# A change to a kernel

A Trainium2 kernel in Tile for eight cores. Each change is traced through the code before it is run; then its result is given, and at the end why.

## The inputs

From the reference program:

~~~python
kernel_name = 'mk_adj_preln_d4_adj_r2_586047'
~~~

The reference program's inputs, by name, type and shape, before any split over the cores:

~~~text
x: bfloat16 [4096, 128]
adj: bfloat16 [4096, 4096]
L0_gnn_weight: bfloat16 [128, 128]
L0_gnn_bias: bfloat16 [128]
L1_gnn_W: bfloat16 [128, 128]
L1_gnn_b: bfloat16 [128]
L2_gnn_W_in: bfloat16 [128, 128]
L2_gnn_W_out: bfloat16 [128, 128]
L3_gnn_W1: bfloat16 [128, 128]
L3_gnn_b1: bfloat16 [128]
L3_gnn_W2: bfloat16 [128, 128]
L3_gnn_b2: bfloat16 [128]
~~~

## The kernel

This version passes the check below. Parts that the changes do not touch are left out, as marked.

~~~python
import math
from contextlib import ExitStack
import numpy as np
import concourse.bass as bass
import concourse.tile as tile
from concourse import mybir
F32 = mybir.dt.float32
BF16 = mybir.dt.bfloat16
U32 = mybir.dt.uint32
ALU = mybir.AluOpType
ACT = mybir.ActivationFunctionType
AX = mybir.AxisListType
N_CORES = 8
N = 4096
F = 128
R = N // N_CORES
H = 2
T = 2
KT = N // 128
HR = R // H
# ... lines 21 to 24 left out
SMALL = 1e-3
LN_SHIFT = 36
U16 = mybir.dt.uint16
LNEXP = "natural_log_exp_and_others"
def input_shard_spec():
    return {"x": (("core_a", "core_b", "hbm"), None)}
def kernel(tc, ins, outs):
# ... lines 32 to 35 left out
    V, S, G, PE = nc.vector, nc.scalar, nc.gpsimd, nc.tensor
    with ExitStack() as st:
        st.enter_context(tc.manual_schedule(engines={mybir.EngineType.PE}))
        const = st.enter_context(tc.tile_pool(name="const", bufs=1))
        big = st.enter_context(tc.tile_pool(name="big", bufs=1))
        gat = st.enter_context(tc.tile_pool(name="gat", bufs=1))
        small = st.enter_context(tc.tile_pool(name="small", bufs=1))
        psum_cm = ExitStack()
        ps = psum_cm.enter_context(tc.tile_pool(name="ps", bufs=1, space=bass.MemoryType.PSUM))
        early = ExitStack()
        work = early.enter_context(tc.tile_pool(name="work", bufs=1))
        gearly = early.enter_context(tc.tile_pool(name="gearly", bufs=1))
        pid = nc.sync.partition_id()
        def acc_tile(cols, name):
            return ps.tile([128, cols], F32, name=name, tag="acc", bufs=3)
        def sm_tile(shape, dt, name):
            return ps.tile(shape, dt, name=name, tag="sm", bufs=3)
        def nosync(later, earlier):
            tc.add_manual_dep(
                later.ins, earlier.ins.name,
                mybir.DependencyInfo(mybir.DependencyClass.NoSync, mybir.DependencyReason.DATA), reason="table order",
            )
        xs = [const.tile([128, T, F], F32, name=f"xs{h}") for h in range(H)]
        x_bf = const.tile([128, H, T, F], BF16, name="x_bf")
# ... lines 60 to 66 left out
        S.dma_start(out=w["L0_gnn_weight"][:], in_=ins["L0_gnn_weight"][:, :])
        bias_b = const.tile([128, F], BF16, name="bias_b")
        S.dma_start(out=bias_b[:], in_=ins["L0_gnn_bias"][:].partition_broadcast(128))
        bias_c = const.tile([128, 1], BF16, name="bias_c")
        S.dma_start(out=bias_c[:], in_=ins["L0_gnn_bias"][:].unsqueeze(1))
        S.preload_act_table_set(LNEXP)
        stage_cm = tc.tile_pool(name="stage", bufs=1)
        stage = stage_cm.__enter__()
        a_nat = [stage.tile([128, H, T, 1024], BF16, name=f"a_nat{c}") for c in range(4)]
        for c in range(4):
            for h in range(H):
                nc.sync.dma_start(
                    out=a_nat[c][:, h],
                    in_=adj[bass.ds(pid * R + h * HR, HR), c * 1024 : (c + 1) * 1024].rearrange("(p t) k -> p t k", t=T),
                )
        for name in ("L1_gnn_W", "L2_gnn_W_in", "L2_gnn_W_out", "L3_gnn_W1", "L3_gnn_W2"):
            nc.sync.dma_start(out=w[name][:], in_=ins[name][:, :])
        b_l1 = const.tile([1, T, F], BF16, name="b_l1")
        for t in range(T):
            nc.sync.dma_start(out=b_l1[:, t], in_=ins["L1_gnn_b"][:].unsqueeze(0))
        b1c = const.tile([128, 1], BF16, name="b1c")
        nc.sync.dma_start(out=b1c[:], in_=ins["L3_gnn_b1"][:].unsqueeze(1))
        b2_b = const.tile([128, F], BF16, name="b2_b")
# ... lines 90 to 96 stand in the diff
        def column(value, name, parts=128, cols=1):
            c = const.tile([parts, cols], F32, name=name)
            G.memset(c[:], value)
            return c
# ... lines 101 to 115 stand in the diff
        GS = [128, N_CORES, T, F]
        g_xt, g_h1 = pair(gearly, GS, BF16, "g_xt"), pair(gearly, GS, BF16, "g_h1")
        g_x1, g_h2 = pair(gearly, GS, BF16, "g_x1"), pair(gearly, GS, BF16, "g_h2")
# ... lines 119 to 130 stand in the diff
        m_h2, m_hd, m_u = pair(gat, MS, BF16, "m_h2"), pair(gat, MS, BF16, "m_hd"), pair(gat, MS, BF16, "m_u")
# ... lines 132 to 147 stand in the diff
        def sm(name, cols):
            return small.tile([128, cols], F32, name=name)
        def vts(o, i, s1, op0, s2=None, op1=None):
            if op1 is None:
                return V.tensor_scalar(out=o, in0=i, scalar1=s1, scalar2=None, op0=op0)
            return V.tensor_scalar(out=o, in0=i, scalar1=s1, scalar2=s2, op0=op0, op1=op1)
        def power(dst, src, e, bias=0.0):
            first = S.activation(dst, src, ACT.Ln, bias=bias)
            return first, S.activation(dst, dst, ACT.Exp, scale=e)
        def ln_norm2(dst, src):
            return S.activation(dst, src, ACT.Ln, scale=float(2.0**LN_SHIFT))
        def norm_of(dst, lnv):
# ... lines 160 to 181 stand in the diff
            return lambda r, h, t: aT[:, r, h, t, rh * HR : (rh + 1) * HR]
        def half_pass(acc, g, rh, first=False, last=False, lo=0, hi=N_CORES * T):
            gt, h = g
            for i in range(lo, hi):
                r, t = divmod(i, T)
                PE.matmul(
                    acc, lhsT=gt[:, r, t], rhs=row_cols(rh)(r, h, t), start=first and i == 0,
                    stop=last and i == N_CORES * T - 1,
                )
        def both_halves(accs, g, h, first):
            ms = []
            for r in range(N_CORES):
                for t in range(T):
                    for rh in range(H):
                        ms.append(
                            PE.matmul(
                                accs[rh][:], lhsT=g[:, r, t], rhs=row_cols(rh)(r, h, t), start=first and r + t == 0,
                                stop=False,
                            )
                        )
            return ms[0]
        def big_pass(g, name, finish):
            accs = [acc_tile(HR, f"{name}{rh}") for rh in range(H)]
            both_halves(accs, g[0], 0, True)
            half_pass(accs[0][:], (g[1], 1), 0, last=True)
            half_pass(accs[1][:], (g[1], 1), 1, hi=8)
            finish(0, accs[0])
            half_pass(accs[1][:], (g[1], 1), 1, lo=8, last=True)
            finish(1, accs[1])
        def keep_warm(n):
            wt = acc_tile(512, f"warm{len(warmed)}")
            warmed.append(wt)
# ... lines 214 to 260 stand in the diff
        vts(hbc[:], bias_c[:], run[:], ALU.mult)
# ... lines 262 to 286 stand in the diff
        V.tensor_copy(wb[:], wb_ps[:, 0:1])
        transpose_rows(1)
        for i in range(HT):
            PE.matmul(wb_ps[:, 1 + i : 2 + i], lhsT=hT[:, i], rhs=wb[:], start=True, stop=True)
        mh = sm("mh", HT)
        V.tensor_copy(mh[:], wb_ps[:, 1:])
        def two_artanh_over(dst, q, clip, name):
            qq, l1, l2 = sm("qq_" + name, HT), sm("l1_" + name, HT), sm("l2_" + name, HT)
            vts(l2[:], q, SMALL, ALU.max, clip, ALU.min)
            S.activation(l1[:], l2[:], ACT.Ln, bias=1.0, scale=1.0)
            S.activation(l2[:], l2[:], ACT.Ln, bias=1.0, scale=-1.0)
            vts(qq[:], q, SMALL, ALU.max)
            V.reciprocal(qq[:], qq[:])
            V.tensor_sub(l1[:], l1[:], l2[:])
            V.tensor_mul(dst, l1[:], qq[:])
        def norm(dst, n2):
            vts(n2, n2, MIN_NORM2, ALU.max)
            ln_norm2(dst, n2)
            norm_of(dst, dst)
        kap, n2h, nh, n2m, nm = sm("kap", HT), sm("n2h", HT), sm("nh", HT), sm("n2m", HT), sm("nm", HT)
        junk = work.tile([128, F], F32, name="junk")
        for i in range(HT):
            S.activation(junk[:], h0[i // T][:, i % T], ACT.Square, accum_out=n2h[:, i : i + 1])
        norm(nh[:], n2h[:])
        two_artanh_over(kap[:], nh[:], ONE_MINUS, "x")
        vts(kap[:], kap[:], 0.5, ALU.mult)
# ... lines 313 to 326 stand in the diff
        V.tensor_mul(x2[:], x2[:], x2[:])
        V.tensor_mul(xy[:], rs[:], mh[:])
        vts(den[:], xy[:], 2.0, ALU.mult, 1.0, ALU.add)
        vts(cb[:], x2[:], -1.0, ALU.mult, 1.0, ALU.add)
        vts(ca[:], den[:], y2[:], ALU.add)
        V.scalar_tensor_tensor(out=den[:], in0=x2[:], scalar=y2[:], in1=den[:], op0=ALU.mult, op1=ALU.add)
        q1, q2, q3 = sm("q1", HT), sm("q2", HT), sm("q3", HT)
        V.tensor_mul(q2[:], cb[:], xy[:])
        V.tensor_mul(q1[:], ca[:], x2[:])
        V.tensor_mul(q3[:], cb[:], cb[:])
        V.scalar_tensor_tensor(out=q1[:], in0=q2[:], scalar=2.0, in1=q1[:], op0=ALU.mult, op1=ALU.add)
        V.tensor_mul(q1[:], q1[:], ca[:])
        V.scalar_tensor_tensor(out=q1[:], in0=q3[:], scalar=y2[:], in1=q1[:], op0=ALU.mult, op1=ALU.add)
        vts(q1[:], q1[:], MIN_NORM2, ALU.max)
        ln_norm2(q2[:], q1[:])
        norm_of(q2[:], q2[:])
        rden = sm("rden", HT)
        vts(den[:], den[:], 1e-15, ALU.max)
        V.reciprocal(rden[:], den[:])
        V.tensor_mul(q2[:], q2[:], rden[:])
        ff, al, be = sm("ff", HT), sm("al", HT), sm("be", HT)
        vts(rden[:], rden[:], 0.5, ALU.mult)
        V.tensor_mul(al[:], ca[:], rs[:])
        V.tensor_mul(al[:], al[:], rden[:])
        V.tensor_mul(be[:], cb[:], rden[:])
        two_artanh_over(ff[:], q2[:], MAXNORM, "p")
        V.tensor_mul(be[:], be[:], ff[:])
        V.tensor_mul(al[:], al[:], ff[:])
        tmp = work.tile([128, HT, F], F32, name="tmp")
        for h in range(H):
            for t in range(T):
                i = h * T + t
                S.mul(tmp[:, i], hb[:], be[:, i : i + 1])
                V.scalar_tensor_tensor(
                    out=m_xt[h][:, t], in0=mx[:, i], scalar=al[:, i : i + 1], in1=tmp[:, i], op0=ALU.mult, op1=ALU.add
                )
# ... lines 363 to 368 stand in the diff
        )
        def load_cols(rs_, after):
            for r in rs_:
                for h in range(H):
                    lo = r * R + h * HR
                    d = nc.sync.dma_start(
                        out=a_col[:, r, h], in_=adj[lo : lo + HR, bass.ds(pid * R, R)].rearrange("(p t) c -> p t c", t=T)
                    )
                    tc.add_manual_dep(
                        d.ins, after.ins.name,
# ... lines 379 to 397 stand in the diff
            for t in range(T):
                PE.matmul(nrm_ps[:, t : t + 1], lhsT=s2[:, t * 128 : (t + 1) * 128], rhs=ones_t[:, 0:1], start=True, stop=True)
            r_ps = sm_tile([128, T, 128], BF16, f"r_ps{h}")
            for t in range(T):
                PE.transpose(r_ps[:, t], rT[:, t * 128 : (t + 1) * 128], ident[:])
            for t in range(T):
                PE.matmul(nrm_ps[:, T + t : T + t + 1], lhsT=r2[:, t * 128 : (t + 1) * 128], rhs=ones_t[:, 0:1], start=True, stop=True)
            v2, lv = sm(f"v2{h}", 2 * T), sm(f"lv{h}", 2 * T)
            nr, gg, vn, cf = sm(f"nr{h}", T), sm(f"gg{h}", T), sm(f"vn{h}", T), sm(f"cf{h}", T)
            vts(v2[:], nrm_ps[:], MIN_NORM2, ALU.max)
            ln_norm2(lv[:], v2[:])
            inv_norm_of(gg[:], lv[:, 0:T])
            norm_of(nr[:], lv[:, T:])
            vts(gg[:], gg[:], ART_MAX, ALU.mult, 1.0, ALU.min)
            V.tensor_mul(vn[:], nr[:], gg[:])
            vts(vn[:], vn[:], SMALL, ALU.max)
            tanh_over(cf[:], vn[:], f"s{h}", T)
            V.tensor_mul(cf[:], cf[:], gg[:])
            for t in range(T):
                V.scalar_tensor_tensor(
                    out=xs[h][:, t], in0=r_ps[:, t], scalar=cf[:, t : t + 1], in1=xs[h][:, t], op0=ALU.mult, op1=ALU.add
                )
            last_lnexp.append(layernorm_relu(m_h1[h], h, f"a{h}")[1])
            gather(g_h1[h][:], m_h1[h][:], PTF)
        accs = [acc_tile(HR, f"s_acc{rh}") for rh in range(H)]
        load_cols(range(N_CORES), both_halves(accs, g_xt[0], 0, True))
        half_pass(accs[0][:], (g_xt[1], 1), 0, last=True)
        half_pass(accs[1][:], (g_xt[1], 1), 1, hi=8)
# ... lines 426 to 432 stand in the diff
                PE.matmul(
                    zz[h][:].rearrange("p t f -> p (t f)"), lhsT=ones_t[0:1, :], rhs=b_l1[:].rearrange("o t f -> o (t f)"),
                    start=True, stop=False,
                )
            return zz
        def l1_half(zz, acc, h, name):
            nT = work.tile([128, HR], BF16, name=f"nT{name}{h}")
# ... lines 440 to 449 stand in the diff
        silus = []
        zza = l1_bias("a")
        def finish_l1a(h, acc):
            l1_half(zza, acc, h, "a")
            silus.append(S.activation(m_x1[h][:], zza[h][:], ACT.Silu))
# ... lines 455 to 465 stand in the diff
            silus.append(S.activation(sl[h][:], zzb[h][:], ACT.Silu))
        big_pass(g_x1, "q_acc", finish_l1b)
        to_lnexp = S.preload_act_table_set(LNEXP)
        for i in silus:
            nosync(i, to_silu)
            nosync(to_lnexp, i)
        for h in range(H):
# ... lines 473 to 496 stand in the diff
        rdeg = const.tile([128, 2 * HT], F32, name="rdeg")
        vts(rdeg[:], deg[:], 0.0, ALU.is_le)
        V.tensor_max(rdeg[:], rdeg[:], deg[:])
# ... lines 500 to 533 stand in the diff
        for h in range(H):
            gather(hd_view[h], m_hd[h][:], PTF)
        early.close()
        work = st.enter_context(tc.tile_pool(name="work2", bufs=1))
        vpool = st.enter_context(tc.tile_pool(name="vpool", bufs=1))
        NCH, NBUF = 4, 3
        pk = [[vpool.tile([128, 4, HR], U32, name=f"pk{b}_{c}") for c in range(NCH)] for b in range(NBUF)]
        for b in range(NBUF):
            for c in range(NCH):
                ch, q = divmod(c, 2)
                G.iota(pk[b][c][:], pattern=[[R, 4], [1, HR]], base=q * 4 * R + ch * HR, channel_multiplier=0)
# ... lines 545 to 557 stand in the diff
            zT_ps = sm_tile([128, HR], F32, f"zT_ps{h}")
            PE.matmul(zT_ps[:], lhsT=w["L3_gnn_W1"][:], rhs=yT[:], start=True, stop=True)
            z1 = work.tile([128, HR], F32, name=f"z1{h}")
            S.activation(z1[:], zT_ps[:], ACT.Identity, bias=b1f[:])
            z1v = z1[:].rearrange("f (t p) -> f t p", t=T)
            V.scalar_tensor_tensor(
# ... lines 564 to 593 stand in the diff
        d2n = [const.tile([128, T], F32, name=f"d2n{h}") for h in range(H)]
        gr = [[vpool.tile([128, F], BF16, name=f"gr{i}_{j}") for j in range(4)] for i in range(HT)]
        def nearest(h):
            sv = s4[h]
            for t in range(T):
                words = mx8[h * T + t][:].bitcast(BF16)
                vts(sv[:, t], words[:, 1:8:2], -2.0, ALU.mult, 0.0, ALU.max)
            S.activation(sv[:], sv[:], ACT.Ln, bias=eps10[:])
            S.activation(sv[:], sv[:], ACT.Exp, scale=0.5)
            S.activation(sv[:], sv[:], ACT.Exp, scale=-0.5)
            deg2 = sm(f"deg2{h}", T)
            V.tensor_reduce(out=deg2[:], in_=sv[:], op=ALU.add, axis=AX.X)
            V.tensor_add(deg2[:], deg2[:], deg[:, h * T : (h + 1) * T])
            power(d2n[h][:], deg2[:], -0.5)
# ... lines 608 to 623 stand in the diff
                ch, q = divmod(c, 2)
                vps = ps2.tile([128, 4, HR], F32, name="vps", tag="vps", bufs=2)
                halves = [(vps[:, 2 * k : 2 * k + 2], slice(q * 4 + 2 * k, q * 4 + 2 * k + 2)) for k in range(2)]
                for o_, sl_ in halves:
                    PE.matmul(o_, lhsT=lh, rhs=g_z[ch][:, sl_], start=True, stop=False)
                for o_, sl_ in halves:
                    PE.matmul(o_, lhsT=sq_rows[:], rhs=g_sq[ch][:, sl_], start=False, stop=True)
# ... lines 631 to 668 stand in the diff
                for j in range(4):
                    if j % 2:
                        S.mul(dg[i][:, j], ident[:], cw[:, t, j : j + 1])
                    else:
                        vts(dg[i][:, j], ident[:], cw[:, t, j : j + 1], ALU.mult)
                for j in range(4):
                    PE.matmul(
                        o_ps[h][:, t * 128 : (t + 1) * 128], lhsT=gr[i][j][:], rhs=dg[i][:, j], start=False,
                        stop=(t == T - 1 and j == 3),
                    )
            oo = work.tile([128, HR], BF16, name=f"oo{h}")
            S.copy(oo[:], o_ps[h][:])
            f_ps = ps2.tile([128, T, F], F32, name="f_ps", tag="x", bufs=2)
            for t in range(T):
                PE.matmul(f_ps[:, t], lhsT=oo[:, t * 128 : (t + 1) * 128], rhs=w["L3_gnn_W2"][:], start=True, stop=True)
            for t in range(T):
                V.scalar_tensor_tensor(
                    out=m_out[h][:, t], in0=f_ps[:, t], scalar=d2n[h][:, t : t + 1], in1=xb[h][:, t], op0=ALU.mult, op1=ALU.add
                )
            gather(g_out[h][:], m_out[h][:], PTF)
# ... lines 689 to 692 left out
~~~

## The check

Each version is built for the chip and then run in the instruction-level simulator with its race detector on. The run must end, and the outputs must be finite and agree with the reference within bounds. A version can fail by a data race, a semaphore race, a deadlock, NaN or inf, wrong values, a read of memory that it has not written, or a refusal by the build. The simulator fills memory that was never written with NaN and refuses most reads of bytes that still belong to an earlier tile. Tile gives a tile its slot at its first write; tiles of one tag take their slots in the order in which the code first writes them, while other ready work may be reordered; a deadlock over slots is found when the kernel is built.

## Change 1, to the kernel above

~~~diff
--- before.py
+++ after.py
@@ -90,7 +90,9 @@
         nc.sync.dma_start(out=b2_b[:], in_=ins["L3_gnn_b2"][:].partition_broadcast(128))
         ident = const.tile([128, 128], BF16, name="ident")
         ones_t = const.tile([128, 128], BF16, name="ones_t")
+        wide = const.tile([128, 512], BF16, name="wide")
         G.memset(ones_t[:], 1.0)
+        V.memset(wide[:], 0.0)
         G.affine_select(
             out=ident[:], in_=ones_t[:], pattern=[[-1, 128]], compare_op=ALU.is_equal, fill=0.0, base=0, channel_multiplier=1
         )
@@ -101,15 +103,8 @@
         eps5 = column(1e-5, "eps5")
         half_up = column(0.5 * LN_SHIFT * math.log(2.0), "half_up")
         half_dn = column(-0.5 * LN_SHIFT * math.log(2.0), "half_dn")
-        one_f = column(1.0, "one_f", 1)
-        eps10 = column(1e-10, "eps10")
-        mh_row = column(-0.5, "mh_row", cols=3)
-        nsel1, nsel2 = column(-1.0, "nsel1", 3), column(-1.0, "nsel2", 3)
-        for i, c in enumerate((nsel1, nsel2)):
-            G.affine_select(
-                out=c[:], in_=c[:], pattern=[[0, 1]], compare_op=ALU.is_gt, fill=0.0, base=-i, channel_multiplier=1
-            )
         mask16 = const.tile([128, 16], BF16, name="mask16")
+        HT = H * T
         aT = big.tile([128, N_CORES, H, T, R], BF16, name="aT")
         def pair(pool, shape, dt, name):
             return [pool.tile(shape, dt, name=f"{name}{h}") for h in range(H)]
@@ -119,12 +114,8 @@
         g_hd, g_u, g_out = pair(gat, GS, BF16, "g_hd"), pair(gat, GS, BF16, "g_u"), pair(gat, GS, BF16, "g_out")
         g_z = pair(gat, [128, N_CORES, HR], BF16, "g_z")
         g_sq = pair(gat, [128, N_CORES, HR], BF16, "g_sq")
-        sq_rows = const.tile([128, 128], BF16, name="sq_rows")
-        G.affine_select(
-            out=sq_rows[:], in_=ones_t[:], pattern=[[0, 128]], compare_op=ALU.is_gt, fill=0.0, base=3, channel_multiplier=-1
-        )
-        for h in range(H):
-            G.memset(g_sq[h][:], 0.0)
+        for h in range(H):
+            V.memset(g_sq[h][:], 0.0)
         g_rho = gat.tile([128, N_CORES, H, HR], BF16, name="g_rho")
         MS = [128, T, F]
         m_xt, m_h1, m_x1 = pair(gat, MS, BF16, "m_xt"), pair(gat, MS, BF16, "m_h1"), pair(gat, MS, BF16, "m_x1")
@@ -132,16 +123,18 @@
         m_out = pair(gat, MS, BF16, "m_out")
         m_z, m_sq = pair(gat, [128, HR], BF16, "m_z"), pair(gat, [3, HR], BF16, "m_sq")
         m_rho = pair(gat, [128, HR], BF16, "m_rho")
+        m_cs = gat.tile([128, N_CORES, HT], F32, name="m_cs")
+        g_cs = gat.tile([128, N_CORES, HT], F32, name="g_cs")
         hd_view = [hd_dram[:, :].rearrange("(r h p t) f -> h p r t f", r=N_CORES, h=H, t=T)[h] for h in range(H)]
         dests = [b[:] for g in (g_xt, g_h1, g_x1, g_h2, g_hd, g_u, g_out, g_z) for b in g] + hd_view
-        dests += [g_rho[:, :, h] for h in range(H)] + [g_sq[h][0:3] for h in range(H)]
+        dests += [g_rho[:, :, h] for h in range(H)] + [g_sq[h][0:3] for h in range(H)] + [g_cs[:]]
         cc = st.enter_context(
             tc.collective(replica_groups=[list(range(N_CORES))], shared_outs=dests, sems=len(dests))
         )
         free_sems = list(cc.sems)
-        def gather(dst, src, pattern):
+        def gather(dst, src, pattern, how="repeat"):
             s = free_sems.pop(0)
-            inc = cc.remote_dma_broadcast_einops(dst, src, remote_sem=s, repeat=pattern)
+            inc = cc.remote_dma_broadcast_einops(dst, src, remote_sem=s, **{how: pattern})
             cc.wait_inc(s, inc, acquire=[dst])
         PTF = "R p t f -> S p R t f"
         PF = "R p f -> S p R f"
@@ -160,22 +153,23 @@
             return S.activation(dst, lnv, ACT.Exp, scale=0.5, bias=half_dn[:])
         def inv_norm_of(dst, lnv):
             return S.activation(dst, lnv, ACT.Exp, scale=-0.5, bias=half_up[:])
-        def layernorm_relu(dst, h, name, rscale=None):
+        def layernorm_relu(dst, h, name, rscale=None, src=None):
+            src = xs[h][:] if src is None else src
             bn = work.tile([128, T, 6], F32, name="bn" + name)
             mv = work.tile([128, T, 2], F32, name="mv" + name)
             rstd = work.tile([128, T], F32, name="rstd" + name)
             nb = work.tile([128, T], F32, name="nb" + name)
             for t in range(T):
-                V.bn_stats(out=bn[:, t], in_=xs[h][:, t])
+                V.bn_stats(out=bn[:, t], in_=src[:, t])
             for t in range(T):
                 V.bn_aggr(out=mv[:, t], in_=bn[:, t])
             ends = power(rstd[:], mv[:, :, 1], -0.5, bias=eps5[:])
             if rscale is not None:
                 V.tensor_mul(rstd[:], rstd[:], rscale)
             V.scalar_tensor_tensor(out=nb[:], in0=mv[:, :, 0], scalar=-1.0, in1=rstd[:], op0=ALU.mult, op1=ALU.mult)
-            S.activation(dst[:, 0], xs[h][:, 0], ACT.Relu, bias=nb[:, 0:1], scale=rstd[:, 0:1])
+            S.activation(dst[:, 0], src[:, 0], ACT.Relu, bias=nb[:, 0:1], scale=rstd[:, 0:1])
             nrm = work.tile([128, F], BF16, name="nrm" + name)
-            vts(nrm[:], xs[h][:, 1], rstd[:, 1:2], ALU.mult, nb[:, 1:2], ALU.add)
+            vts(nrm[:], src[:, 1], rstd[:, 1:2], ALU.mult, nb[:, 1:2], ALU.add)
             vts(dst[:, 1], nrm[:], 0.0, ALU.max)
             return ends
         def row_cols(rh):
@@ -214,47 +208,42 @@
             for _ in range(n):
                 PE.matmul(wt[:], lhsT=ones_t[:], rhs=wide[:], start=True, stop=True)
         warmed = []
-        wide = const.tile([128, 512], BF16, name="wide")
-        G.memset(wide[:], 0.0)
-        for h in range(H):
-            V.tensor_copy(xs[h][:], x_bf[:, h])
+        for h in range(H):
+            G.tensor_copy(xs[h][:], x_bf[:, h])
         h0 = pair(work, [128, T, F], BF16, "h0")
         for h in range(H):
-            layernorm_relu(h0[h], h, f"x{h}")
+            layernorm_relu(h0[h], h, f"x{h}", src=x_bf[:, h])
         def tanh_over(dst, q, name, cols):
             e, rq = sm("te_" + name, cols), sm("tr_" + name, cols)
-            S.activation(e[:], q, ACT.Exp, scale=2.0)
+            S.activation(e[:], q, ACT.Exp, scale=-2.0)
             V.reciprocal(rq[:], q)
             vts(e[:], e[:], 1.0, ALU.add)
             V.reciprocal(e[:], e[:])
-            vts(e[:], e[:], -2.0, ALU.mult, 1.0, ALU.add)
+            vts(e[:], e[:], 2.0, ALU.mult, -1.0, ALU.add)
             V.scalar_tensor_tensor(out=dst, in0=e[:], scalar=MAXNORM, in1=rq[:], op0=ALU.min, op1=ALU.mult)
         w0T_ps = sm_tile([128, 128], BF16, "w0T_ps")
-        keep_warm(3)
+        keep_warm(2)
         PE.transpose(w0T_ps[:], w["L0_gnn_weight"][:], ident[:])
         w0T = const.tile([128, F], BF16, name="w0T")
         V.tensor_copy(w0T[:], w0T_ps[:])
-        keep_warm(6)
-        HT = H * T
+        keep_warm(5)
         hT_ps = sm_tile([128, HT, 128], BF16, "hT_ps")
         hT = work.tile([128, HT, 128], BF16, name="hT")
         for h in range(H):
             for t in range(T):
                 PE.transpose(hT_ps[:, h * T + t], h0[h][:, t], ident[:])
             V.tensor_copy(hT[:, h * T : (h + 1) * T], hT_ps[:, h * T : (h + 1) * T])
-        keep_warm(3)
-        un2, un, run, rq, y2 = sm("un2", 1), sm("un", 1), sm("run", 1), sm("rq", 1), sm("y2", 1)
+        mx = sm_tile([128, HT, F], F32, "mx")
+        for i in range(HT):
+            PE.matmul(mx[:, i], lhsT=hT[:, i], rhs=w0T[:], start=True, stop=True)
+        un2, un, run, y2 = sm("un2", 1), sm("un", 1), sm("run", 1), sm("y2", 1)
         bsq = small.tile([128, F], F32, name="bsq")
         S.activation(bsq[:], bias_b[:], ACT.Square, accum_out=un2[:])
         vts(un2[:], un2[:], MIN_NORM2, ALU.max)
         ln_norm2(un[:], un2[:])
         norm_of(un[:], un[:])
-        vts(rq[:], un[:], SMALL, ALU.max)
-        vts(un[:], rq[:], 30.0, ALU.min)
+        vts(un[:], un[:], SMALL, ALU.max)
         tanh_over(run[:], un[:], "b", 1)
-        V.reciprocal(rq[:], rq[:])
-        V.tensor_mul(run[:], run[:], un[:])
-        V.tensor_mul(run[:], run[:], rq[:])
         hb = const.tile([128, F], F32, name="hb")
         vts(hb[:], bias_b[:], run[:], ALU.mult)
         hbc = const.tile([128, 1], BF16, name="hbc")
@@ -262,25 +251,27 @@
         V.tensor_mul(y2[:], run[:], run[:])
         V.tensor_mul(y2[:], y2[:], un2[:])
         n_pt = []
+        cs_ps = acc_tile(KT, "cs_ps")
         def transpose_rows(r):
             sv = a_nat[r // 2][:, :, :, (r % 2) * R : (r % 2 + 1) * R].rearrange("p i j (h k s) -> p (i j) h k s", h=H, s=T)
             for h in range(H):
-                tag, bufs = ("pt", 2) if len(n_pt) % 5 < 2 else ("acc", 3)
+                tag, bufs = ("pt", 2) if len(n_pt) % 4 < 2 else ("acc", 3)
                 n_pt.append(h)
                 pt = ps.tile([128, T, HT, 128], BF16, name="pt", tag=tag, bufs=bufs)
                 for t in range(T):
+                    k = (r * H + h) * T + t
                     for i in range(HT):
                         PE.transpose(pt[:, t, i], sv[:, i, h, :, t], ident[:])
+                        PE.matmul(
+                            cs_ps[:, k : k + 1], lhsT=sv[:, i, h, :, t], rhs=ones_t[:, 0:1], start=(i == 0), stop=(i == HT - 1)
+                        )
                 dst = aT[:, r, h].rearrange("p k (i q) -> p k i q", i=HT)
-                if r == 0 or (r >= 5 and h == 0):
+                if r >= 5 or (r == 0 and h == 0):
                     V.tensor_copy(dst, pt[:])
                 else:
                     for t in range(T):
                         S.copy(dst[:, t], pt[:, t])
         transpose_rows(0)
-        mx = sm_tile([128, HT, F], F32, "mx")
-        for i in range(HT):
-            PE.matmul(mx[:, i], lhsT=hT[:, i], rhs=w0T[:], start=True, stop=True)
         wb_ps = sm_tile([128, 1 + HT], F32, "wb_ps")
         PE.matmul(wb_ps[:, 0:1], lhsT=w["L0_gnn_weight"][:], rhs=hbc[:], start=True, stop=True)
         wb = small.tile([128, 1], BF16, name="wb")
@@ -313,14 +304,10 @@
         for i in range(HT):
             S.activation(junk[:], mx[:, i], ACT.Square, accum_out=n2m[:, i : i + 1])
         norm(nm[:], n2m[:])
-        arg, rca, rs = sm("arg", HT), sm("rca", HT), sm("rs", HT)
-        V.tensor_mul(rca[:], kap[:], nm[:])
-        vts(arg[:], rca[:], SMALL, ALU.max, 30.0, ALU.min)
-        vts(rca[:], rca[:], SMALL, ALU.max)
+        arg, rs = sm("arg", HT), sm("rs", HT)
+        V.tensor_mul(arg[:], kap[:], nm[:])
+        vts(arg[:], arg[:], SMALL, ALU.max)
         tanh_over(rs[:], arg[:], "m", HT)
-        V.reciprocal(rca[:], rca[:])
-        V.tensor_mul(kap[:], kap[:], arg[:])
-        V.tensor_mul(kap[:], kap[:], rca[:])
         V.tensor_mul(rs[:], rs[:], kap[:])
         x2, xy, ca, cb, den = sm("x2", HT), sm("xy", HT), sm("ca", HT), sm("cb", HT), sm("den", HT)
         V.tensor_mul(x2[:], rs[:], nm[:])
@@ -363,6 +350,7 @@
             gather(g_xt[h][:], m_xt[h][:], PTF)
         for r in range(2, N_CORES):
             transpose_rows(r)
+        V.tensor_copy(m_cs[:], cs_ps[:].rearrange("p (r k) -> p r k", r=N_CORES))
         stage_cm.__exit__(None, None, None)
         a_col = early.enter_context(tc.tile_pool(name="acol", bufs=1)).tile(
             [128, N_CORES, H, T, R], BF16, name="a_col"
@@ -379,19 +367,31 @@
                         mybir.DependencyInfo(mybir.DependencyClass.Sync, mybir.DependencyReason.DATA),
                         reason="after the gather",
                     )
+        sq_rows = const.tile([128, 128], BF16, name="sq_rows")
+        G.affine_select(
+            out=sq_rows[:], in_=ones_t[:], pattern=[[0, 128]], compare_op=ALU.is_gt, fill=0.0, base=3, channel_multiplier=-1
+        )
+        one_f = column(1.0, "one_f", 1)
+        eps10 = column(1e-10, "eps10")
+        mh_row = column(-0.5, "mh_row", cols=3)
+        nsel1, nsel2 = column(-1.0, "nsel1", 3), column(-1.0, "nsel2", 3)
+        for i, c in enumerate((nsel1, nsel2)):
+            G.affine_select(
+                out=c[:], in_=c[:], pattern=[[0, 1]], compare_op=ALU.is_gt, fill=0.0, base=-i, channel_multiplier=1
+            )
         rsum_ps = ps.tile([128, 512], F32, name="rsum_ps", tag="pt", bufs=2)
-        csum_ps = ps.tile([128, 512], F32, name="csum_ps", tag="pt", bufs=2)
         def sums(dst, src, lo, hi):
             for k in range(lo, hi):
                 r, h, t = k // 4, (k // 2) % 2, k % 2
                 PE.matmul(dst[:], lhsT=ones_t[:], rhs=src[:, r, h, t], start=(k == 0), stop=(k == KT - 1))
-        sums(rsum_ps, aT, 0, 8)
         last_lnexp = []
         def finish_l0(h, acc):
+            sT = work.tile([128, HR], BF16, name=f"sT{h}")
+            S.copy(sT[:], acc[:])
+            rT = work.tile([128, HR], BF16, name=f"rT{h}")
+            vts(rT[:], sT[:], 0.0, ALU.max)
             s2 = work.tile([128, HR], BF16, name=f"s2{h}")
-            S.activation(s2[:], acc[:], ACT.Square)
-            rT = work.tile([128, HR], BF16, name=f"rT{h}")
-            vts(rT[:], acc[:], 0.0, ALU.max)
+            V.tensor_tensor(out=s2[:], in0=sT[:], in1=sT[:], op=ALU.mult)
             r2 = work.tile([128, HR], BF16, name=f"r2{h}")
             V.tensor_tensor(out=r2[:], in0=rT[:], in1=rT[:], op=ALU.mult)
             nrm_ps = sm_tile([128, 2 * T], F32, f"nrm_ps{h}")
@@ -426,7 +426,8 @@
         finish_l0(0, accs[0])
         half_pass(accs[1][:], (g_xt[1], 1), 1, lo=8, last=True)
         finish_l0(1, accs[1])
-        sums(rsum_ps, aT, 8, KT)
+        gather(g_cs[:], m_cs[:], "R p S k -> S p R k", "rearrange")
+        sums(rsum_ps, aT, 0, 22)
         def l1_bias(name):
             zz = [sm_tile([128, T, F], F32, f"zz{name}{h}") for h in range(H)]
             for h in range(H):
@@ -440,10 +441,6 @@
             V.tensor_copy(nT[:], acc[:])
             for t in range(T):
                 PE.matmul(zz[h][:, t], lhsT=nT[:, t * 128 : (t + 1) * 128], rhs=w["L1_gnn_W"][:], start=False, stop=(t == T - 1))
-        rsum_b = const.tile([1, 512], F32, name="rsum_b")
-        V.tensor_copy(rsum_b[:], rsum_ps[0:1, :])
-        d_b = const.tile([128, 512], F32, name="d_b")
-        last_lnexp += power(d_b[:], rsum_ps[:], -0.5)
         to_silu = S.preload_act_table_set("silu_and_others")
         for i in last_lnexp:
             nosync(to_silu, i)
@@ -455,11 +452,6 @@
             gather(g_x1[h][:], m_x1[h][:], PTF)
         big_pass(g_h1, "n_acc", finish_l1a)
         zzb = l1_bias("b")
-        deg_ps = sm_tile([128, 2 * HT], F32, "deg_ps")
-        for i in range(HT):
-            h, t = divmod(i, T)
-            PE.matmul(deg_ps[:, i : i + 1], lhsT=rsum_b[0:1, i * 128 : (i + 1) * 128], rhs=one_f[:], start=True, stop=True)
-        sums(csum_ps, a_col, 0, 6)
         sl = pair(work, [128, T, F], F32, "sl")
         def finish_l1b(h, acc):
             l1_half(zzb, acc, h, "b")
@@ -473,24 +465,31 @@
             V.tensor_add(xs[h][:], xs[h][:], sl[h][:])
             nosync(layernorm_relu(m_h2[h], h, f"b{h}")[0], to_lnexp)
             gather(g_h2[h][:], m_h2[h][:], PTF)
-        sums(csum_ps, a_col, 6, KT)
-        csum_b = const.tile([1, 512], F32, name="csum_b")
-        V.tensor_copy(csum_b[:], csum_ps[0:1, :])
+        sums(rsum_ps, aT, 22, KT)
+        keep_warm(6)
+        rsum_b = const.tile([1, 512], F32, name="rsum_b")
+        V.tensor_copy(rsum_b[:], rsum_ps[0:1, :])
+        d_b = const.tile([128, 512], F32, name="d_b")
+        for i in power(d_b[:], rsum_ps[:], -0.5):
+            nosync(i, to_lnexp)
+        deg = const.tile([128, 2 * HT], F32, name="deg")
+        V.tensor_reduce(out=deg[:, HT:], in_=g_cs[:].rearrange("p r k -> p k r"), op=ALU.add, axis=AX.X)
+        o_acc = acc_tile(512, "o_acc")
         i_acc = [acc_tile(HR, f"i_acc{rh}") for rh in range(H)]
-        o_acc = acc_tile(512, "o_acc")
-        for r in range(N_CORES):
-            for t in range(T):
-                for rh in range(H):
-                    PE.matmul(i_acc[rh][:], lhsT=g_h2[0][:, r, t], rhs=row_cols(rh)(r, 0, t), start=(r + t == 0), stop=False)
-                PE.matmul(o_acc[:], lhsT=g_h2[0][:, r, t], rhs=a_col[:, r, 0, t], start=(r + t == 0), stop=False)
-        for i in range(HT):
-            h, t = divmod(i, T)
-            PE.matmul(
-                deg_ps[:, HT + i : HT + i + 1], lhsT=csum_b[:].rearrange("o (h p t) -> o h t p", h=H, t=T)[:, h, t],
-                rhs=one_f[:], start=True, stop=True,
-            )
-        deg = const.tile([128, 2 * HT], F32, name="deg")
-        V.tensor_copy(deg[:], deg_ps[:])
+        for h in range(H):
+            for i in range(N_CORES * T):
+                r, t = divmod(i, T)
+                PE.matmul(
+                    o_acc[:], lhsT=g_h2[h][:, r, t], rhs=a_col[:, r, h, t], start=(h + i == 0),
+                    stop=(h == 1 and i == N_CORES * T - 1),
+                )
+            if h == 0:
+                deg_ps = sm_tile([128, HT], F32, "deg_ps")
+                for i in range(HT):
+                    PE.matmul(
+                        deg_ps[:, i : i + 1], lhsT=rsum_b[0:1, i * 128 : (i + 1) * 128], rhs=one_f[:], start=True, stop=True
+                    )
+        V.tensor_copy(deg[:, 0:HT], deg_ps[:])
         d_nat = const.tile([128, HT], F32, name="d_nat")
         for i in power(d_nat[:], deg[:, 0:HT], -0.5):
             nosync(i, to_lnexp)
@@ -500,34 +499,35 @@
         V.reciprocal(rdeg[:], rdeg[:])
         rd_nat = const.tile([128, HT], F32, name="rd_nat")
         V.reciprocal(rd_nat[:], d_nat[:])
-        for r in range(N_CORES):
-            for t in range(T):
-                PE.matmul(o_acc[:], lhsT=g_h2[1][:, r, t], rhs=a_col[:, r, 1, t], start=False, stop=(r == 7 and t == T - 1))
         oT = work.tile([128, 512], BF16, name="oT")
         V.tensor_copy(oT[:], o_acc[:])
         oTv = oT[:].rearrange("f (h p t) -> f h t p", h=H, t=T)
+        both_halves(i_acc, g_h2[0], 0, True)
+        pout, pin = [None] * H, [None] * H
+        def l2_add(h, src, i0):
+            for t in range(T):
+                i = i0 + h * T + t
+                last = V.scalar_tensor_tensor(
+                    out=xs[h][:, t], in0=src[:, t], scalar=rdeg[:, i : i + 1], in1=xs[h][:, t], op0=ALU.mult, op1=ALU.add
+                )
+            return last
+        for h in range(H):
+            pout[h] = sm_tile([128, T, F], F32, f"pout{h}")
+            for t in range(T):
+                PE.matmul(pout[h][:, t], lhsT=oTv[:, h, t], rhs=w["L2_gnn_W_out"][:], start=True, stop=True)
+            l2_add(h, pout[h], HT)
         half_pass(i_acc[0][:], (g_h2[1], 1), 0, last=True)
         iT = pair(work, [128, HR], BF16, "iT")
         S.copy(iT[0][:], i_acc[0][:])
-        half_pass(i_acc[1][:], (g_h2[1], 1), 1, hi=8)
-        pout, pin = [None] * H, [None] * H
-        for h in range(H):
-            pout[h] = sm_tile([128, T, F], F32, f"pout{h}")
-            for t in range(T):
-                PE.matmul(pout[h][:, t], lhsT=oTv[:, h, t], rhs=w["L2_gnn_W_out"][:], start=True, stop=True)
+        half_pass(i_acc[1][:], (g_h2[1], 1), 1, hi=6)
         for h in range(H):
             pin[h] = sm_tile([128, T, F], F32, f"pin{h}")
             for t in range(T):
                 PE.matmul(pin[h][:, t], lhsT=iT[h][:, t * 128 : (t + 1) * 128], rhs=w["L2_gnn_W_in"][:], start=True, stop=True)
             if h == 0:
-                half_pass(i_acc[1][:], (g_h2[1], 1), 1, lo=8, last=True)
-                V.tensor_copy(iT[1][:], i_acc[1][:])
-            for src, i0 in ((pout[h], HT), (pin[h], 0)):
-                for t in range(T):
-                    i = i0 + h * T + t
-                    V.scalar_tensor_tensor(
-                        out=xs[h][:, t], in0=src[:, t], scalar=rdeg[:, i : i + 1], in1=xs[h][:, t], op0=ALU.mult, op1=ALU.add
-                    )
+                half_pass(i_acc[1][:], (g_h2[1], 1), 1, lo=6, last=True)
+                S.copy(iT[1][:], i_acc[1][:])
+            last_add = l2_add(h, pin[h], 0)
             layernorm_relu(m_hd[h], h, f"c{h}", rscale=d_nat[:, h * T : (h + 1) * T])
             gather(g_hd[h][:], m_hd[h][:], PTF)
         keep_warm(12)
@@ -545,13 +545,15 @@
         xb = [work.tile([128, T, F], F32, name=f"xb{h}") for h in range(H)]
         for h in range(H):
             G.tensor_tensor(out=xb[h][:], in0=xs[h][:], in1=b2_b[:].unsqueeze(1).to_broadcast([128, T, F]), op=ALU.add)
-        idx16 = const.tile([128, 4 * HT + 1], U16, name="idx16")
-        G.memset(idx16[:, 4 * HT :], 0)
+        idx16 = [const.tile([128, 4 * T + 1], U16, name=f"idx16_{h}") for h in range(H)]
+        for h in range(H):
+            G.memset(idx16[h][:, 4 * T :], 0)
         with nc.allow_low_precision("a column of the identity's blocks holds a single one"):
-            V.tensor_reduce(out=mask16[:], in_=ident[:].rearrange("p (g q) -> p q g", q=16), op=ALU.add, axis=AX.X)
+            mk = V.tensor_reduce(out=mask16[:], in_=ident[:].rearrange("p (g q) -> p q g", q=16), op=ALU.add, axis=AX.X)
+        nosync(mk, last_add)
         b1f = const.tile([128, 1], F32, name="b1f")
         G.tensor_copy(b1f[:], b1c[:])
-        own_sq = const.tile([128, HT], F32, name="own_sq")
+        own_sq = [const.tile([128, T], F32, name=f"own_sq{h}") for h in range(H)]
         def finish_l3(h, acc):
             yT = work.tile([128, HR], BF16, name=f"yT{h}")
             V.tensor_tensor(out=yT[:], in0=acc[:], in1=d_b[:, h * HR : (h + 1) * HR], op=ALU.mult)
@@ -564,30 +566,49 @@
                 out=m_z[h][:].rearrange("f (p t) -> f t p", t=T), in0=z1v, scalar=0.1, in1=z1v, op0=ALU.mult, op1=ALU.max
             )
             gather(g_z[h][:], m_z[h][:], PF)
-        big_pass(g_hd, "y_acc", finish_l3)
-        for h in range(H):
+        sq_ps = [None] * H
+        def square_rows(h):
             zsq = work.tile([128, HR], F32, name=f"zsq{h}")
-            V.tensor_tensor(out=zsq[:], in0=m_z[h][:], in1=m_z[h][:], op=ALU.mult)
-            sq_ps = sm_tile([3, HR], F32, f"sq_ps{h}")
-            PE.matmul(sq_ps[:], lhsT=mh_row[:], rhs=zsq[:], start=True, stop=True)
+            S.activation(zsq[:], m_z[h][:], ACT.Square)
+            sq_ps[h] = sm_tile([3, HR], F32, f"sq_ps{h}")
+            PE.matmul(sq_ps[h][:], lhsT=mh_row[:], rhs=zsq[:], start=True, stop=True)
+        accs = [acc_tile(HR, f"y_acc{rh}") for rh in range(H)]
+        both_halves(accs, g_hd[0], 0, True)
+        half_pass(accs[0][:], (g_hd[1], 1), 0, last=True)
+        half_pass(accs[1][:], (g_hd[1], 1), 1, hi=5)
+        finish_l3(0, accs[0])
+        half_pass(accs[1][:], (g_hd[1], 1), 1, lo=5, last=True)
+        keep_warm(1)
+        square_rows(0)
+        finish_l3(1, accs[1])
+        keep_warm(3)
+        square_rows(1)
+        keep_warm(4)
+        def near(e, o, i):
+            return S.copy(o, i) if e else V.tensor_copy(o, i)
+        for h in range(H):
             hi = work.tile([3, HR], BF16, name=f"hi{h}")
             left = work.tile([3, HR], F32, name=f"left{h}")
-            S.copy(hi[:], sq_ps[:])
-            V.scalar_tensor_tensor(out=left[:], in0=hi[:], scalar=nsel1[:], in1=sq_ps[:], op0=ALU.mult, op1=ALU.add)
-            S.copy(hi[:], left[:])
+            near(h, hi[:], sq_ps[h][:])
+            V.scalar_tensor_tensor(out=left[:], in0=hi[:], scalar=nsel1[:], in1=sq_ps[h][:], op0=ALU.mult, op1=ALU.add)
+            near(h, hi[:], left[:])
             V.scalar_tensor_tensor(out=m_sq[h][:], in0=hi[:], scalar=nsel2[:], in1=left[:], op0=ALU.mult, op1=ALU.add)
             gather(g_sq[h][0:3], m_sq[h][:], PF)
-        keep_warm(8)
-        own_ps = sm_tile([128, HT], F32, "own_ps")
-        for i in range(HT):
-            h, t = divmod(i, T)
-            PE.matmul(
-                own_ps[:, i : i + 1], lhsT=m_sq[h][:].rearrange("o (p t) -> o t p", t=T)[:, t], rhs=ones_t[0:3, 0:1],
-                start=True, stop=True,
-            )
-        vts(own_sq[:], own_ps[:], 1.0 + 2.0**-21, ALU.mult)
         psum_cm.close()
         ps2 = st.enter_context(tc.tile_pool(name="ps2", bufs=1, space=bass.MemoryType.PSUM))
+        def own_squares(h):
+            own_ps = ps2.tile([128, T], F32, name=f"own_ps{h}", tag="x", bufs=2)
+            for t in range(T):
+                PE.matmul(
+                    own_ps[:, t : t + 1], lhsT=m_sq[h][:].rearrange("o (p t) -> o t p", t=T)[:, t], rhs=ones_t[0:3, 0:1],
+                    start=True, stop=True,
+                )
+            vts(own_sq[h][:], own_ps[:], 1.0 + 2.0**-21, ALU.mult)
+        def keep_warm2(n):
+            wt = ps2.tile([128, 512], F32, name=f"warm2_{len(warmed)}", tag="x", bufs=2)
+            warmed.append(wt)
+            for _ in range(n):
+                PE.matmul(wt[:], lhsT=ones_t[:], rhs=wide[:], start=True, stop=True)
         mx8 = [const.tile([128, 8], F32, name=f"mx8_{i}") for i in range(HT)]
         idx = [const.tile([128, 4], U32, name=f"idx{i}") for i in range(HT)]
         s4 = [const.tile([128, T, 4], F32, name=f"s4_{h}") for h in range(H)]
@@ -608,16 +629,21 @@
             ra = sm(f"ra{h}", T)
             V.tensor_mul(ra[:], d2n[h][:], rd_nat[:, h * T : (h + 1) * T])
             rdg = work.tile([128, T, 128], BF16, name=f"rdg{h}")
-            for t in range(T):
-                S.mul(rdg[:, t], ident[:], ra[:, t : t + 1])
+            S.mul(rdg[:, 0], ident[:], ra[:, 0:1])
+            vts(rdg[:, 1], ident[:], ra[:, 1:2], ALU.mult)
+            for t in range(T):
+                vts(m_u[h][:, t], m_hd[h][:, t], ra[:, t : t + 1], ALU.mult)
+            return rdg
+        def send_scaled(h, rdg):
             rho_ps = ps2.tile([128, T, 128], F32, name="rho_ps", tag="x", bufs=2)
             PE.matmul(rho_ps[:].rearrange("p t q -> p (t q)"), lhsT=ones_t[:], rhs=rdg[:].rearrange("p t q -> p (t q)"), start=True, stop=True)
             S.copy(m_rho[h][:].rearrange("m (p t) -> m t p", t=T), rho_ps[:])
             gather(g_rho[:, :, h], m_rho[h][:], PF)
-            for t in range(T):
-                vts(m_u[h][:, t], m_hd[h][:, t], ra[:, t : t + 1], ALU.mult)
             gather(g_u[h][:], m_u[h][:], PTF)
+        o_ps = [ps2.tile([128, HR], F32, name=f"o_ps{h}", tag="o", bufs=2) for h in range(H)]
         for i in range(HT):
+            if i % T == 0:
+                own_squares(i // T)
             lh = m_z[i // T][:].rearrange("f (p t) -> f t p", t=T)[:, i % T]
             cand = work.tile([128, NCH, 8], F32, name=f"cand{i}")
             for c in range(NCH):
@@ -631,38 +657,45 @@
                 words = pk[i % NBUF][c]
                 S.activation(
                     words[:].bitcast(BF16).rearrange("p c (n w) -> p c n w", w=2)[:, :, :, 1], vps[:], ACT.Identity,
-                    bias=own_sq[:, i : i + 1],
+                    bias=own_sq[i // T][:, i % T : i % T + 1],
                 )
                 V.max(out=cand[:, c], in_=words[:].bitcast(F32).rearrange("p c n -> p (c n)"))
             V.max(out=mx8[i][:], in_=cand[:].rearrange("p a e -> p (a e)"))
             low = mx8[i][:].bitcast(U16)[:, 0:8:2]
             V.tensor_copy(idx[i][:], low)
-            V.tensor_copy(idx16[:, 4 * i : 4 * i + 4], low)
+            V.tensor_copy(idx16[i // T][:, 4 * (i % T) : 4 * (i % T) + 4], low)
             for j in range(4):
                 G.indirect_dma_start(
                     out=gr[i][j][:], out_offset=None, in_=hd_dram[:, :],
                     in_offset=bass.IndirectOffsetOnAxis(ap=idx[i][:, j : j + 1], axis=0),
                 )
-            if i % T == T - 1:
-                nearest(i // T)
-        NI = 4 * HT * 16
-        rg = work.tile([128, NI + 2], BF16, name="rg")
-        G.indirect_copy(rg[:], g_rho[:].rearrange("p r h n -> p (r h n)"), idx16[:], i_know_this_is_slow=True)
-        rm = work.tile([128, 4 * HT, 16], BF16, name="rm")
-        V.tensor_tensor(
-            out=rm[:], in0=rg[:, 0:NI].rearrange("p (s q) -> p s q", q=16),
-            in1=mask16[:].unsqueeze(1).to_broadcast([128, 4 * HT, 16]), op=ALU.mult,
-        )
-        rho4 = work.tile([128, 4 * HT], F32, name="rho4")
-        V.tensor_reduce(out=rho4[:], in_=rm[:], op=ALU.add, axis=AX.X)
-        o_ps = [ps2.tile([128, HR], F32, name=f"o_ps{h}", tag="o", bufs=2) for h in range(H)]
-        both_halves(o_ps, g_u[0], 0, True)
-        both_halves(o_ps, g_u[1], 1, False)
+            if i == T - 1:
+                rdg0 = nearest(0)
+            elif i == T:
+                send_scaled(0, rdg0)
+            elif i == HT - 1:
+                both_halves(o_ps, g_u[0], 0, True)
+                keep_warm2(8)
+                send_scaled(1, nearest(1))
+                keep_warm2(6)
+                both_halves(o_ps, g_u[1], 1, False)
+        NI = 4 * T * 16
+        rho4 = []
+        for h in range(H):
+            rg = work.tile([128, NI + 4], BF16, name=f"rg{h}")
+            G.indirect_copy(rg[:], g_rho[:].rearrange("p r h n -> p (r h n)"), idx16[h][:], i_know_this_is_slow=True)
+            rm = work.tile([128, 4 * T, 16], BF16, name=f"rm{h}")
+            V.tensor_tensor(
+                out=rm[:], in0=rg[:, 0:NI].rearrange("p (s q) -> p s q", q=16),
+                in1=mask16[:].unsqueeze(1).to_broadcast([128, 4 * T, 16]), op=ALU.mult,
+            )
+            rho4.append(work.tile([128, T, 4], F32, name=f"rho4_{h}"))
+            V.tensor_reduce(out=rho4[h][:].rearrange("p t j -> p (t j)"), in_=rm[:], op=ALU.add, axis=AX.X)
         dg = [vpool.tile([128, 4, 128], BF16, name=f"dg{i}") for i in range(HT)]
         for h in range(H):
             cw = work.tile([128, T, 4], F32, name=f"cw{h}")
             V.tensor_tensor(
-                out=cw[:], in0=s4[h][:], in1=rho4[:].rearrange("p (i j) -> p i j", j=4)[:, h * T : (h + 1) * T], op=ALU.mult
+                out=cw[:], in0=s4[h][:], in1=rho4[h][:], op=ALU.mult
             )
             for t in range(T):
                 i = h * T + t
~~~

### Trace

1. Hunks in order:
   - `wide` moves up, with its memset on V.
   - The small constants move down; `HT` moves up.
   - The `g_sq` memsets move to V.
   - `m_cs`, `g_cs`, one more dest and the `how` argument arrive.
   - `layernorm_relu` gains `src`.
   - `xs` is copied by G, `tanh_over` changes sign, `mx` moves up.
   - `cs_ps` (tag `acc`) joins `transpose_rows`.
   - The clips are dropped.
   - `cs_ps` is evacuated to `m_cs` and the constants are built late.
   - `finish_l0` goes through `sT`; `csum_ps` is removed and `rsum_ps` is split at 22.
   - L2 is reordered (`o_acc` first).
   - `idx16` and `own_sq` are split by half, `square_rows` is interleaved, and `own_ps` goes to `ps2` tag `x`.
   - The rho and `g_u` sends are staged inside the search loop, and `rg` is split.

2. Moved names. `HT` is set before `m_cs`. `wide` and `ones_t` are written before `keep_warm(2)`. `one_f` is first read in the `deg_ps` matmul, `mh_row` in `square_rows`, `nsel1`, after its own in-place `affine_select`, in the later loop, `eps10` in `nearest`, and `sq_rows` in the search; all stand after the new `column` calls. `half_up` and `half_dn` stay put. No early reader is left.

3. First layernorm. `src=x_bf[:, h]` is [128, T, F] bf16, so `src[:, t]` is [128, 128]; statistics stay F32. `xs` is read later, in `finish_l0`, as `in1=xs[h][:, t]`, and G writes it from `x_bf`, SBUF to SBUF, which GpSimd may do. Tile sees that write and read.

4. `tanh_over`: e = exp(-2q), then 2/(1+e) - 1 = tanh q. Could dropping the 30 clip overflow? For large q, e goes to 0 and the result to 1, so no. The old bias path gave tanh(min)/min · min/max, which is tanh(un)/un; the new one gives that directly. For `rs`, tanh(arg)/arg times `kap` equals the old product. The SMALL floor remains, so `V.reciprocal(rq[:], q)` is safe.

5. Tag `sm` (3 slots): `w0T_ps`, `hT_ps`, `mx`, then `wb_ps` as the fourth. It takes the slot of `w0T_ps`, freed by `V.tensor_copy(w0T[:], w0T_ps[:])`. `mx` is 4·128·4 = 2048 bytes, one bank. The later `nrm_ps0` waits on `hT_ps` or similar, already copied.

6. Tag `acc` (3 slots): `warm0`, `warm1`, then `cs_ps`, first written at r=0, h=0. It is held until `V.tensor_copy(m_cs[:], ...)`. The `pt` tiles with `len(n_pt) % 4` of 2 or 3 use the other two slots. r=0 uses tag `pt` twice, r=1 uses `acc` twice, r=7 `acc` twice. Can `cs_ps` starve `s_acc0` and `s_acc1`? The copy needs only the matmuls of r=0 to r=7, which precede them on PE, so no cycle forms.

7. Groups in `cs_ps`. Column k runs i=0..3, start at 0 and stop at 3, closed before k+1 starts. The Trainium skill's PSUM page says a first matmul clears the bank's written bits, not its data; finished columns keep their sums. k goes 0, 1, ... 31. The interleaved transposes write `pt`, another bank. No group is open across another's start.

8. Values. `sv[:, i, h, :, t]` has column r·512 + h·256 + k·2 + t; the output partition is k, which matches node order `(p t)`. `m_cs[p, S, k]` goes to core S at `g_cs[p, R, k]` by "R p S k -> S p R k". Summing R gives the full column sum in `deg[:, HT:]`, in h·T+t order, as the old `csum_b` view did. Dests number 16 + 2 + 2 + 2 + 1 = 23 and gathers also 23, so `pop(0)` never runs dry. The body of the helper `cc.remote_dma_broadcast_einops` is not shown, so the `rearrange` keyword rests on that unseen code. `g_cs` has no earlier writer or reader on the core.

9. `finish_l0`: `sT` is bf16, `rT` and `s2` come from it; each rounds once more, a small effect on a norm. `sT` adds 1 KiB in total while `csum_b` (2 KiB) goes, so space does not tighten noticeably.

10. `rsum_ps` holds its `pt` slot through 0..21 and then 22..31. start is only at k=0, stop at 31; `csum_ps` no longer exists and no other `pt` tile is written afterwards. `d_b` is first read in `finish_l3`, and its `power` is tied after `to_lnexp`, so the table is right.

11. L2 slots. `acc`: `q_acc0`, `q_acc1`, warm, `o_acc`, `i_acc0`, `i_acc1`; first writes follow that order. `i_acc` waits for `q_acc1` and warm, both finished. `sm`: `zzb0`, `zzb1`, `deg_ps`, `pout0`, `pout1`, `pin0`, `pin1`. Does `pin1` wait on something behind it? It needs a `pout` slot, freed by `l2_add(h, pout[h], HT)`, which needs `rdeg`, from `deg_ps` and `g_cs`; all are earlier. `half_pass` covers 0..5 and 6..15 without a gap.

12. L3. `sm`: `zT_ps0`, `sq_ps0`, `zT_ps1`, `sq_ps1`; the fourth takes `zT_ps0`'s slot, read by the `z1` activation. Warm tiles take `acc` slots whose readers precede. All `ps` tiles are read before `psum_cm.close()`. `last_add` precedes `mk`, so that edge points forward.

13. `ps2`: `vps` 2·4 KiB = 4 banks, `x` 2, `o` 2, eight in all. `x` order: `own_ps0`, `own_ps1` (i=2), `rho_ps` (i=2), warm, `rho_ps`, warm, `f_ps`; each has a reader or is write-only. At i=1 `rdg0` is made, at i=2 `send_scaled(0, rdg0)` sends half 0, at i=3 `both_halves(o_ps, g_u[0], 0, True)` reads `g_u[0]`. Could cores block each other there? Every core sends half 0 before that wait, and half 1 before `g_u[1]`. The `o_ps` groups start once and end with the `dg` matmuls.

14. `idx16[h]` has 9 columns, 9·16 = 144 indices for `rg` of 132; the old was 272 for 258. Columns 0..7 are written at i%T = 0, 1 and column 8 by G. `rm` reads 0..127, `rho4[h]` is [T, 4] and `cw` matches it. Both halves of `g_rho` are gathered before `indirect_copy` reads all of it.

15. Weighing: no fault follows from the printed lines. The riskiest new access is `cs_ps`, accumulated between transposes in the shared `acc` tag and sent by an all-to-all. It is closed by the start/stop per column and the `m_cs` copy ahead of `stage_cm.__exit__`. The remaining doubt is the unseen `rearrange` path. The forecast is a pass.

Verdict before the run: it passes the check (chance of passing: 79 in 100).

### Result

The version passed the check.

## Why change 1 passed

A near version failed with a data race:

~~~text
concourse.bass_interp.WorkerRaceCondition: Worker process crashed during simulation: 1 (exit code 1), 2 (exit code 1), 3 (exit code 1), 4 (exit code 1), 5 (exit code 1), 6 (exit code 1), 7 (exit code 1), 8 (exit code 1)
Worker 1 raised bass_rust.RaceCondition: Multi-core race on g_sq0_192: prior op issued by core 0, current op issued by core 1 (detected on core 0)
WRITE(g_sq0_192) without proper synchronization with prior op WRITE(g_sq0_192) which is core 0 Pool instruction #21, but this WRITE is only synchronized with core 0 Pool instructions through #19.
[cut]
~~~

From that version to this one:

~~~diff
--- before.py
+++ after.py
@@ -115,4 +115,6 @@
         g_z = pair(gat, [128, N_CORES, HR], BF16, "g_z")
         g_sq = pair(gat, [128, N_CORES, HR], BF16, "g_sq")
+        for h in range(H):
+            V.memset(g_sq[h][:], 0.0)
         g_rho = gat.tile([128, N_CORES, H, HR], BF16, name="g_rho")
         MS = [128, T, F]
@@ -370,6 +372,4 @@
             out=sq_rows[:], in_=ones_t[:], pattern=[[0, 128]], compare_op=ALU.is_gt, fill=0.0, base=3, channel_multiplier=-1
         )
-        for h in range(H):
-            G.memset(g_sq[h][:], 0.0)
         one_f = column(1.0, "one_f", 1)
         eps10 = column(1e-10, "eps10")
~~~

The riskiest place is the clearing of `g_sq`. Peers write rows 0 to 2 of it remotely through `gather(g_sq[h][0:3], m_sq[h][:], PF)`. Each core zeroes all 128 partitions beforehand, because the search matmul reads `g_sq[ch][:, sl_]` over every partition.

A sending core knows nothing of a peer's local memset unless some synchronization between cores carries it. In the passing version `V.memset(g_sq[h][:], 0.0)` stands before `cc = st.enter_context(tc.collective(...))`, which is given these buffers in `shared_outs=dests`. The kernel before the change had its `G.memset(g_sq[h][:], 0.0)` there as well.

The near version differs only in clearing `g_sq` with `G.memset(g_sq[h][:], 0.0)` after `sq_rows`, later than the collective's opening. The repair thus changes the engine as well as the place; the kernel before the change, which cleared on G ahead of the opening and passed, shows that leaving G was not needed. Its message fits: core 1's write to `g_sq0` is "only synchronized with core 0 Pool instructions through #19", while core 0's write is Pool instruction #21. Pool #21 is likely that memset; the message does not print its opcode. The rule, drawn from the message and the two placements: local initialization of a remotely written buffer must precede the synchronization that the remote writers inherit. That the collective's entry supplies it is likely, since its body is not printed. How often the late clear would lose data on a chip was not run.

The trace in hindsight. The forecast was right, but no step tested `g_sq` against peers' writes: step 1 only lists "The `g_sq` memsets move to V", and step 15 names `cs_ps` as the riskiest access instead.

Step 9 says "`sT` adds 1 KiB in total while `csum_b` (2 KiB) goes". `sT` is right: two tiles of 256 bf16 values, 1024 bytes.

Step 11 lists `acc` as "`q_acc0`, `q_acc1`, warm, `o_acc`", which matches the code. The dest count of 23 and the 144 indices against 132 also hold.

Step 8 rests on the helper's unseen `rearrange` path and says so; the result settles that doubt for the simulator. Step 9's "each rounds once more" is true of `s2` but not of `rT`: raising a value already rounded to bf16 to at least 0 gives the same number as rounding after the maximum. Step 12's "All `ps` tiles are read" leaves out the warm tiles, which nothing reads. The verdict turned on neither.

To carry over. When a local memset of a buffer listed in `shared_outs` moves, check that it still stands before the synchronization through which remote senders learn that the buffer is ready, not merely before the local reads.
